# Transformer block: differential attention and ternary feed-forward with low-rank term

A Trainium2 kernel in raw Bass, and a series of changes to it. Each change is traced through the code, then its result is given.

The kernel normalises the input in 512-row chunks, projects it to queries, keys and values, and stages these through DRAM scratch. A loop over 64 pairs (8 batches, 8 head pairs each) takes 16 slots a pair: PE writes scores into PSUM banks 0 to 3, ACT exponentiates them into a four-slot buffer `pr`, PE multiplies them with the values into banks 4 and 5, and DVE adds them up in `acc` for the softmax sums. Post-processing of up to three earlier pairs (sums, norm, output projection, residual in `xr`) is woven into the same loop, with bank 7 shared by several of its steps. The feed-forward part then runs on rows reloaded into `x2`. Each engine has its own program, and counting semaphores alone order the engines and the DMAs.

## The inputs

The reference program's inputs, by name, type and shape:

~~~text
L0_attn_x: float32 [8, 1024, 512]
L0_attn_w_qkv: float32 [512, 1536]
L0_attn_wo: float32 [512, 512]
L0_attn_lambda_q1: float32 [32]
L0_attn_lambda_q2: float32 [32]
L0_attn_lambda_k1: float32 [32]
L0_attn_lambda_k2: float32 [32]
L0_attn_norm_w: float32 [16, 32]
L0_ffn_fast_b: float32 [16, 16]
L0_ffn_w_fc: float32 [2048, 512]
L0_ffn_w_proj: float32 [512, 2048]
L0_ffn_u: float32 [2048, 16]
L0_ffn_v: float32 [16, 512]
L0_ffn_gate: float32 []
~~~

## The kernel

This version passes the check below. Parts that the changes do not touch are left out, as marked.

~~~python
import numpy as np
import concourse.bass as bass
from concourse import mybir
from contextlib import ExitStack
F32 = mybir.dt.float32
FR = mybir.dt.float32r
BF16 = mybir.dt.bfloat16
I32 = mybir.dt.int32
ALU = mybir.AluOpType
ACT = mybir.ActivationFunctionType
AX = mybir.AxisListType
B, S, E, H, HD = 8, 1024, 512, 16, 32
HID, RANK = 2048, 16
NP = H // 2
G = 16 * NP
SCALE = float(1.0 / np.sqrt(np.float32(HD)))
LAMBDA_INIT = 0.8
SAFE, TINY = 41.0, 2.0 ** -10
RING, NPB = 2, 4
NPAIR = B * NP
NSLOT = 16 * NPAIR
NC = 2 * B
NB2 = B * S // 512
TILES = (0, 4, 1, 5, 2, 6, 3, 7)
PIECES = {0: (0, 0, 6), 1: (0, 6, 12), 2: (1, 0, 8), 3: (1, 8, 12), 4: (2, 0, 6), 5: (2, 6, 12)}
STG = 8
ROWS = 50
def n_half(gg, c):
    return 2 * gg + c + 1
def n_add(P, j, t):
    return (2 * P + j) * 7 + max(t, 1)
def sum_bank(P, j):
    return 3 if 2 * P + j == 2 * NPAIR - 1 else 7
def tile_of(m):
    return 2 * m if m < 4 else 2 * (m - 4) + 1
def turned(P):
    return min(12 + P // 4 * 4 + (0, 0, 2, 3)[P % 4], 4 * NC)
def turn_at(P, d):
    C, r = P // 4 + 3, P % 4
    if C >= NC or r == 0:
        return None
    if d == 6:
        return C, r, 4
    if d == 2 and r == 1:
        return C, 0, 5
    return None
def build(nc, x, wqkv, wo, lq1, lq2, lk1, lk2, norm_w, fast_b, w_fc, w_proj, u, v, gate, out):
    x2d = nc.dram_tensor("x2_scratch", [B * S, E], F32, kind="Internal").ap()
    qsc = nc.dram_tensor("q_scratch", [2, 4, 8, 3, 16, S], F32, kind="Internal").ap()
    ksc = nc.dram_tensor("k_scratch", [2, 4, 8, 3, 16, S], F32, kind="Internal").ap()
    vsc = nc.dram_tensor("v_scratch", [2, NP, 128, 8, 64], F32, kind="Internal").ap()
    out_rows = out.rearrange("b s e -> (b s) e")
    with ExitStack() as top:
        ps = top.enter_context(nc.psum_tensor("ps", [128, 8, 512], F32))
        def sem(name):
            return top.enter_context(nc.semaphore(name))
        def sbuf(ctx, name, shape, dt=F32):
            return ctx.enter_context(nc.sbuf_tensor(name, shape, dt))
# ... lines 59 to 114 left out
        pr = sbuf(g1, "pr", [128, NPB, 2, 2, 512])
        acc = sbuf(g1, "acc", [128, 2, 2 * S])
        qst = sbuf(g1, "qst", [128, RING, 2, S], FR)
        kst = sbuf(g1, "kst", [128, RING, 2, S], FR)
# ... lines 119 to 162 left out
        s_sum, s_rln, s_rex, s_pt, s_ot, s_osq, s_rms, s_rmln, s_rmex, s_on, s_tr, s_oth, s_otl, s_owo, s_x2v = (
            sem(n) for n in ("s_sum", "s_rln", "s_rex", "s_pt", "s_ot", "s_osq", "s_rms", "s_rmln", "s_rmex", "s_on",
                             "s_tr", "s_oth", "s_otl", "s_owo", "s_x2v"))
        s_scl, s_lru = sem("s_scl"), sem("s_lru")
        s_abs, s_tern, s_ttr, s_tt, s_w2p, s_w2a, s_w2v, s_vta, s_vtv, s_prow = (
# ... lines 168 to 171 left out
        def stage(Q):
            return stp[:, Q % STG] if Q < 16 else stg[:, Q % 2]
        def stored(e, Q):
            if Q < 16:
                e.wait_ge(s_stp[Q % STG], 48 * (Q // STG + 1))
            else:
                e.wait_ge(s_stg[Q % 2], 48 * (Q // 2 - 7))
# ... lines 179 to 183 left out
        def x_chunk(C):
            return x[C // 2, (C % 2) * 512:(C % 2) * 512 + 512, :].rearrange("(t p) e -> p t e", p=128)
        def wf_part(i, a):
            sc, col = (scf, 4 * i + a) if i < 4 else (scp, i - 4)
            return sc, col, slice(a * 512, a * 512 + 512)
        def gpsimd_program(e):
            e.memset(ident[:], 0.0).then_inc(s_pool, 1)
# ... lines 191 to 207 left out
        def sync_x(e, C):
            if C:
                e.wait_ge(s_xt, 4 * C)
            e.dma_start(xin[:], x_chunk(C)).then_inc(s_x, 16)
# ... lines 212 to 223 left out
        def sync_store_v(e, b, c, st):
            t, V = 4 * c + st, (2 * b + c) * 4 + st
            e.wait_ge(s_v, V + 1)
            if b >= 2 and t in (0, 4):
                last = (b - 1) * NP - 1
                for r in range(RING):
                    e.wait_ge((s_vb if t else s_va)[r], 16 * ((last - 1 + (last - 1 + r) % 2) // 2 + 1))
            e.dma_start(vsc[b % 2, :, :, t, :].rearrange("q p d -> p q d"),
                        vsg[:, V % 2, :].rearrange("p (q d) -> p q d", q=NP)).then_inc(s_vsg[V % 2], 16)
        def sync_store(e, T):
            C, i = divmod(T, 12)
            if i < 8:
                sync_store_qk(e, C // 2, C % 2, i)
            else:
                sync_store_v(e, C // 2, C % 2, i - 8)
        def sync_load_qk(e, P):
            b, q = divmod(P, NP)
            r, tile, s0 = P % RING, q // 2, 4 * (q % 2)
            for m in (tile, tile + 4):
                stored(e, 2 * b * 8 + tile_of(m))
                stored(e, (2 * b + 1) * 8 + tile_of(m))
            if P >= RING:
                e.wait_ge(s_sc, n_half(16 * (P - RING) + 15, 1))
                e.wait_ge(s_shift[r], 64 * (P // RING))
            else:
                e.wait_ge(s_cst, 5)
            for dst, sc in ((qst, qsc), (kst, ksc)):
                for hh in range(2):
                    e.dma_start(dst[64 * hh:64 * hh + 48, r, :, :].bitcast(F32),
                                sc[b % 2, tile, s0 + 2 * hh:s0 + 2 * hh + 2].rearrange("j c d s -> (c d) j s")) \
                        .then_inc(s_ring[r], 16)
        def sync_load_v(e, P, half):
            b, q = divmod(P, NP)
            r, t0 = P % RING, 4 * half
            V = (2 * b + half) * 4 + 3
            e.wait_ge(s_vsg[1], 16 * (V // 2 + 1))
            e.wait_ge(s_vsg[0], 16 * ((V - 1) // 2 + 1))
            if P >= RING:
                e.wait_ge(s_pv, 16 * (P - RING) + 16)
            e.dma_start(vst[:, r, t0:t0 + 4, :], vsc[b % 2, q, :, t0:t0 + 4, :]).then_inc((s_vb if half else s_va)[r], 16)
        def sync_shift(e, P):
            r = P % RING
            e.wait_ge(s_gdve, 34 * (P + 1))
            e.wait_ge(s_flv, 6 * (P // NP + 1))
            if P >= RING:
                e.wait_ge(s_sc, n_half(16 * (P - RING) + 15, 1))
            for hh in range(2):
                for c in range(2):
                    row = 64 * hh + 48 + c
                    e.dma_start(qst[row:row + 1, r, :, :].bitcast(F32).rearrange("o j (st i) -> o (j st) i", i=128),
                                mh[16 * hh:16 * hh + 16, c, :].bitcast(F32)).then_inc(s_shift[r], 16)
        def sync_weights(e, i):
            if i >= 2:
                e.wait_ge(s_tern, 4 * (i - 1))
            else:
                e.wait_ge(s_tile, 24 * B)
            dst = wf[:, i % 2, :].rearrange("p (t e) -> p t e", t=4) if i < 4 else wf[:, i % 2, :]
            e.dma_start(dst, wsrc[i]).then_inc(s_wf[i % 2], 16)
        def sync_low_rank(e):
            for r in range(2):
                e.wait_ge(s_vsg[r], 16 * 2 * NC)
            e.dma_start(us[:], u.rearrange("(t p) r -> p t r", p=128)).then_inc(s_u, 16)
            e.wait_ge(s_pool, 9)
            for t8 in range(8):
                e.dma_start(fba[16 * t8:16 * t8 + 16, :].rearrange("p (q c) -> p q c", q=4)[:, :, 0:16], fb4) \
                    .then_inc(s_fb, 16)
            for q4 in range(4):
                e.dma_start(vrep[32 * q4:32 * q4 + 16, :], v).then_inc(s_fb, 16)
        def sync_post(e, X, d):
            if not 0 <= X < NPAIR:
                return
            b, p = divmod(X, NP)
            if d == 13:
                if X:
                    e.wait_ge(s_x2, 16 * X)
                e.dma_start(xr[:], x[b].rearrange("(d g) e -> g d e", g=32)[4 * p:4 * p + 4]).then_inc(s_xr, 16)
            if d == 16:
                e.wait_ge(s_x2v, X + 1)
                rows = x2d[b * S:(b + 1) * S, :].rearrange("(d g) e -> g d e", g=32)[4 * p:4 * p + 4]
                e.dma_start(rows, xr[:]).then_inc(s_x2, 16)
        def sync_posts(e, P, d):
            for a in range(3, 0, -1):
                sync_post(e, P - a, 8 * (a - 1) + d)
        def sync_rows(e, n):
            e.wait_ge(s_x2, 16 * NP * (n // 2 + 1))
            if n >= 2:
                e.wait_ge(s_res, 4 * (n - 1))
            else:
                e.wait_ge(s_pv, NSLOT - 3 + n)
                e.wait_ge(s_add, n_add(NPAIR - 1, 1, 4 + n))
            e.dma_start(x2[:, n % 2, :, :], x2d[n * 512:(n + 1) * 512, :].rearrange("(t p) e -> p t e", p=128)) \
                .then_inc(s_x2l[n % 2], 16)
        def sync_out(e, n, rt):
            e.wait_ge(s_res, 4 * n + rt + 1)
            rows = n * 512 + rt * 128
            e.dma_start(out_rows[rows:rows + 128, :], fo[:, rt, :]).then_inc(s_out[rt], 16)
        def sync_program(e):
            e.dma_start(gatec, gate.partition_broadcast(128)).then_inc(s_small, 16)
            sync_x(e, 0)
            for k in range(4):
                e.dma_start(wst[:, k, :], wqk[:, k, :]).then_inc(s_w[k], 16)
            for i, l in enumerate((lq1, lk1, lq2, lk2)):
                e.dma_start(lam[:, i, :], l.partition_broadcast(128)).then_inc(s_small, 16)
            for i in range(4):
                e.dma_start(nw[32 * i:32 * i + 32, :], nwr[i // 2], allow_slow_non_contiguous=True) \
# ... lines 329 to 340 left out
            for P in range(NPAIR):
                w, more = P // 4, 3 * P + 24 < 24 * B
                for d in range(8):
                    if d == 0 and P + 1 < NPAIR:
                        sync_load_qk(e, P + 1)
                    if d == 6 and P + 1 < NPAIR:
                        sync_shift(e, P + 1)
                    if d in (2, 4, 6) and more:
                        sync_store(e, 3 * P + 24 + d // 2 - 1)
                    if d in (2, 7) and P + 1 < NPAIR:
                        sync_load_v(e, P + 1, d // 7)
                    if d == 7 and P % 4 == 3 and w + 4 < NC:
                        sync_x(e, w + 4)
                    if d == 7 and P == NPAIR - NP - 1:
                        sync_weights(e, 0)
                        sync_weights(e, 1)
                    if d == 1 and P == NPAIR - NP:
                        sync_low_rank(e)
                    if d == 7 and NPAIR - NP <= P < NPAIR - 2:
                        sync_weights(e, P - (NPAIR - NP) + 2)
                    sync_posts(e, P, d)
            sync_post(e, NPAIR - 3, 16)
            sync_rows(e, 0)
            sync_post(e, NPAIR - 2, 13)
            sync_rows(e, 1)
            sync_post(e, NPAIR - 2, 16)
            sync_post(e, NPAIR - 1, 13)
            sync_post(e, NPAIR - 1, 16)
            for n in range(NB2):
                if n:
                    for rt in range(4):
                        sync_out(e, n - 1, rt)
                    if n + 1 < NB2:
                        sync_rows(e, n + 1)
            for rt in range(4):
                sync_out(e, NB2 - 1, rt)
            for rt in range(4):
                e.wait_ge(s_out[rt], 16 * NB2)
        def pe_turn(e, C, k, bk):
            e.wait_ge(s_lnv, 16 * (C + 1))
            for st in range(4):
                t = e.transpose(ps[:, bk, st * 128:(st + 1) * 128], xin[:, st, k * 128:(k + 1) * 128], ident[:])
            t.then_inc(s_xt, 1)
        def tile_read(e, T):
            C, i = divmod(T, 12)
            if i < 8:
                e.wait_ge(s_ql, 8 * C + i + 1)
            else:
                e.wait_ge(s_v, 4 * C + i - 7)
        def pe_tile(e, T, bk, n0, n1):
            C, i = divmod(T, 12)
            if n0 == 0 and T == 0:
                e.wait_ge(s_wl, 4)
            for n in range(n0, n1):
# ... lines 395 to 399 left out
                if i < 8:
                    m0 = TILES[i] * 128
                    t = e.matmul(ps[:, bk, :], w[:, k, m0:m0 + 128], xx[:, k, :], start=(n == 0), stop=(n == 11))
                else:
                    st = i - 8
                    t = e.matmul(ps[:, bk, :], xx[:, k, st * 128:(st + 1) * 128], w[:, k, 2 * E:3 * E],
                                 start=(n == 0), stop=(n == 11))
            if n1 == 12:
                t.then_inc(s_tile, 1)
        def pe_flag(e, b, n):
            if n == 0:
                e.wait_ge(s_flv, 6 * b + 2)
                if b:
                    e.wait_ge(s_rln, 2 * (b * NP - 1))
                else:
                    e.wait_ge(s_xtl, 12)
                e.matmul(ps[0:8, 7, 0:4], ind[:], nmx[:, 24:28], start=True, stop=True).then_inc(s_flp, 1)
            else:
                e.wait_ge(s_flv, 6 * b + 4)
                e.matmul(ps[0:1, 7, 8:9], nfl[0:8, 4:5], ones[0:8, 0:1], start=True, stop=True).then_inc(s_flp, 1)
        def load_flag(e, b):
            e.wait_ge(s_flv, 6 * b + 5)
            return e.value_load(fl[0:1, 0:1], min_val=0, max_val=8)
        def pe_shift(e, flag, P):
            r, base_pe, base_dve = P % RING, 33 * P, 34 * P
            with e.If(flag > 0):
                e.wait_ge(s_ring[r], 64 * (P // RING + 1))
                if P:
                    e.wait_ge(s_exp, n_half(16 * (P - 1) + 11, 0))
                else:
                    e.wait_ge(s_v, 8)
# ... lines 431 to 444 left out
        def pe_score(e, P, k, c):
# ... lines 446 to 449 left out
            if gg:
                e.wait_ge(s_exp, n_half(gg - 1, c))
            elif c == 0:
                e.wait_ge(s_ql, 16)
                e.wait_ge(s_v, 8)
            for hh in range(2):
                rows = slice(64 * hh, 64 * hh + ROWS)
                ins = e.matmul(ps[:, 2 * c + hh, :], kst[rows, r, j, t * 128:(t + 1) * 128],
                               qst[rows, r, j, c * 512:(c + 1) * 512], start=True, stop=True)
            ins.then_inc(s_sc, 1)
        def pe_pv(e, gg):
            P, k = divmod(gg, 16)
            j, t, r, sl = k // 8, k % 8, P % RING, gg % NPB
            e.wait_ge(s_exp, n_half(gg, 1))
            if k == 0:
                e.wait_ge(s_va[r], 16 * (P // RING + 1))
            if k == 4:
                e.wait_ge(s_vb[r], 16 * (P // RING + 1))
            if t == 0:
# ... lines 469 to 471 left out
                    e.wait_ge(s_xtl, 12)
                if j == 0:
                    e.wait_ge(s_xtl, turned(P))
                    if P >= 2:
                        e.wait_ge(s_otl, P - 1)
                elif P:
                    e.wait_ge(s_rmln, P)
            for hh in range(2):
                for c in range(2):
                    c4 = 2 * hh + c
                    ins = e.matmul(ps[32 * c4:32 * c4 + 32, 4 + j, :], vst[:, r, t, 32 * hh:32 * hh + 32],
                                   pr[:, sl, c, hh, :], start=(t == 0), stop=(t == 7), skip_group_check=True)
            ins.then_inc(s_pv, 1)
        def pe_sum(e, X, j):
            e.wait_ge(s_add, n_add(X, j, 7))
            bk = sum_bank(X, j)
            if bk == 3:
                e.wait_ge(s_exp, 2 * NSLOT)
            elif j == 0:
                e.wait_ge(s_rln, 2 * X)
                e.wait_ge(s_flv, 6 * min((X + 1) // NP + 1, B) - 1)
            else:
                e.wait_ge(s_rln, 2 * X + 1)
                if X >= 2:
                    e.wait_ge(s_x2v, X - 1)
            for hh in range(2):
                for c in range(2):
                    c4 = 2 * hh + c
                    t = e.matmul(ps[32 * c4:32 * c4 + 32, bk, :], ones[:], acc[:, j, (2 * c + hh) * 512:(2 * c + hh + 1) * 512],
                                 start=True, stop=True, skip_group_check=True)
            t.then_inc(s_sum, 1)
        def pe_post(e, X, d):
            if not 0 <= X < NPAIR:
                return
            if d == 3:
                e.wait_ge(s_osq, X + 1)
                e.wait_ge(s_pt, 2 * X + 2)
                e.wait_ge(s_xtl, min(turned(X + 1) + (X % 4 == 0), 4 * NC))
                for n in range(2):
                    c = slice(n * 256, n * 256 + 256)
                    t = e.matmul(ps[:, 5, c], blk[:], sq[:, c], start=(n == 0), stop=True, skip_group_check=True)
                t.then_inc(s_rms, 1)
            if d == 7:
                e.wait_ge(s_on, X + 1)
                e.wait_ge(s_pt, min(2 * X + 3, 2 * NPAIR))
                e.wait_ge(s_xtl, turned(X + 2))
                if X:
                    e.wait_ge(s_otl, X)
                for kk in range(4):
                    t = e.transpose(ps[:, 4, kk * 128:(kk + 1) * 128], on[:, kk * 128:(kk + 1) * 128], ident[:])
                t.then_inc(s_tr, 1)
            if d in (14, 15):
                if d == 14:
                    e.wait_ge(s_otl, X + 1)
                    e.wait_ge(s_rln, 2 * X + 5 if X < NPAIR - 2 else 2 * NPAIR - (X == NPAIR - 2))
                    e.wait_ge(s_wol, 1)
                    if X == NPAIR - 1:
                        e.wait_ge(s_yl, 4)
                    if X:
                        e.wait_ge(s_x2v, X)
                for kk in range(2 * d - 28, 2 * d - 26):
                    for i, (o_, w_) in enumerate(((oth, woh), (oth, wol), (otl, woh))):
                        t = e.matmul(ps[:, 7, :], o_[:, kk, :], w_[:, kk, :], start=(kk == 0 and i == 0),
                                     stop=(kk == 3 and i == 2))
                if d == 15:
                    t.then_inc(s_owo, 1)
        def pe_posts(e, P, d):
            for a in range(3, 0, -1):
                pe_post(e, P - a, 8 * (a - 1) + d)
        def pe_up(e, n, i):
            bf, uu = n % 2, n * 16 + i
            bk = 4 + uu % 2
            if uu >= 2:
                e.wait_ge(s_rb, uu - 1)
            elif uu == 0:
                e.wait_ge(s_otl, NPAIR)
                e.wait_ge(s_w2v, 6)
# ... lines 549 to 553 left out
            for k in range(4):
                for y_ in (yh, yl):
                    e.matmul(ps[:, bk, :], tT[:, k, i * 128:(i + 1) * 128], y_[:, bf, k, :], start=(m == 0), stop=False)
                    m += 1
            if i == 0:
                e.wait_ge(s_za, 2 * (n + 1))
                e.wait_ge(s_zv, 2 * (n + 1))
            e.matmul(ps[:, bk, :], w2s[:, i * 128:(i + 1) * 128], zt[:, bf, :], start=False, stop=True) \
                .then_inc(s_up, 1)
        def pe_down(e, n, i):
# ... lines 564 to 580 left out
        def pe_turn_rows(e, n, k):
            bk = 6 + k % 2
            e.wait_ge(s_lnv, 16 * (2 * B + n + 1))
            if k >= 2:
                e.wait_ge(s_yl, 4 * n + k - 1)
            elif n:
                e.wait_ge(s_zv, 2 * n)
                e.wait_ge(s_za, 2 * n)
                e.wait_ge(s_yl, 4 * n)
            else:
                e.wait_ge(s_tt, 32)
                e.wait_ge(s_rln, 2 * NPAIR)
            for st in range(4):
                t = e.transpose(ps[:, bk, st * 128:(st + 1) * 128], xn[:, st, k * 128:(k + 1) * 128], ident[:])
            t.then_inc(s_yt, 1)
        def pe_low_rank(e, n):
            e.wait_ge(s_yl, 4 * (n + 1))
            if n == 0:
                e.wait_ge(s_vtv, 2)
            i = 0
            for k in range(4):
                for y_ in (yh, yl):
                    t = e.matmul(ps[:, 6, :], vth[:, k, :], y_[:, n % 2, k, :], start=(i == 0), stop=(i == 7))
                    i += 1
            t.then_inc(s_zp, 1)
        def pe_ternary(e, i, m):
            u4 = 4 * i + m
            e.wait_ge(s_tern, u4 + 1)
            if u4:
                e.wait_ge(s_tt, u4)
            else:
                tile_read(e, 24 * B - 1)
            for k in range(4):
                t = e.transpose(ps[:, 6, k * 128:(k + 1) * 128], tt[:, (4 * m + k) * 128:(4 * m + k + 1) * 128], ident[:])
            t.then_inc(s_ttr, 1)
        def pe_low_rank_factors(e):
            e.wait_ge(s_exp, 2 * NSLOT)
            e.wait_ge(s_w2v, 1)
            for g in range(2):
                t = e.transpose(ps[:, 1, g * 128:(g + 1) * 128], us[:, 8 * g:8 * g + 8, :].rearrange("p t r -> p (t r)"),
                                ident[:])
            t.then_inc(s_w2p, 1)
            e.wait_ge(s_fb, 16 * 12)
            for k in range(4):
                t = e.transpose(ps[:, 0, k * 128:(k + 1) * 128], vrep[:, k * 128:(k + 1) * 128], ident[:])
            t.then_inc(s_w2p, 1)
        def pe_low_rank_weights(e, n):
            bk = 2 + n % 2
            e.wait_ge(s_w2v, 2 if n < 2 else n + 1)
            if n == 1:
                e.wait_ge(s_rln, 2 * NPAIR)
            for t4 in range(4):
                i = 4 * n + t4
                t = e.matmul(ps[:, bk, t4 * 128:(t4 + 1) * 128], fbm[:, i % 8, :], ut[:, i // 8, :], start=True,
                             stop=True)
            t.then_inc(s_w2p, 1)
        def pe_row_scales(e):
            e.wait_ge(s_pool, 10)
            e.wait_ge(s_prow, 1)
            e.wait_ge(s_w2v, 2)
            e.matmul(ps[:, 1, :], on1[:], dg[:].rearrange("p a n -> p (a n)"), start=True, stop=True) \
                .then_inc(s_w2p, 1)
        def tensor_program(e):
            e.wait_ge(s_pool, 7)
            for k in range(4):
                pe_turn(e, 0, k, k)
# ... lines 647 to 663 left out
            for P in range(NPAIR):
                q = P % NP
                for d in range(8):
# ... lines 667 to 680 left out
                    if d in PIECES and 3 * P + 24 < 24 * B:
                        a, n0, n1 = PIECES[d]
                        T = 24 + 3 * P + a
# ... lines 684 to 700 left out
                    if last and d < 2 and P > NPAIR - NP:
                        pe_ternary(e, P - (NPAIR - NP) - 1, d + 2)
                    if d == 5 and P + 1 < NPAIR:
                        pe_shift(e, flag, P + 1)
                    pe_score(e, P, k + 1, 1)
                    if gg + 2 < NSLOT:
                        pe_score(e, (gg + 2) // 16, (gg + 2) % 16, 0)
            pe_pv(e, NSLOT - 3)
            pe_pv(e, NSLOT - 2)
            pe_ternary(e, 7, 2)
            pe_pv(e, NSLOT - 1)
            pe_ternary(e, 7, 3)
            pe_post(e, NPAIR - 2, 14)
            pe_post(e, NPAIR - 2, 15)
            pe_low_rank_factors(e)
            pe_sum(e, NPAIR - 1, 1)
            pe_low_rank_weights(e, 0)
            pe_low_rank_weights(e, 1)
            pe_row_scales(e)
            pe_post(e, NPAIR - 1, 3)
            pe_low_rank_weights(e, 2)
            pe_low_rank_weights(e, 3)
            for k in range(4):
                pe_turn_rows(e, 0, k)
            pe_post(e, NPAIR - 1, 7)
            pe_low_rank(e, 0)
            for n in range(NB2):
                for i in range(16):
                    pe_up(e, n, i)
                    if i:
                        pe_down(e, n, i - 1)
                    elif n:
                        pe_down(e, n - 1, 15)
                    if n == 0 and i == 1:
# ... lines 735 to 742 left out
        def act_ln(e, C, mv_, ln_, rs_):
            e.wait_ge(s_lnv, 16 * C + 8)
            e.activation(ln_[:, 0:4], mv_[:, :, 1], ACT.Ln, bias=eps5).then_inc(s_lna, 1)
            e.wait_ge(s_lna, 2 * C + 1)
            e.activation(rs_[:, 0:4], ln_[:, 0:4], ACT.Exp, scale=-0.5).then_inc(s_lna, 1)
        def act_turn(e, C, k, bk):
            e.wait_ge(s_xt, 4 * C + k + 1)
            if C >= 2 and k == 0:
                e.wait_ge(s_tile, 12 * (C - 1))
            e.activation(xth[:, C % 2, k, :], ps[:, bk, :], ACT.Copy).then_inc(s_xth, 1)
        def act_tile(e, T, bk):
            C, i = divmod(T, 12)
            e.wait_ge(s_tile, T + 1)
            if i < 8:
                Q = C * 8 + i
                if Q < 16:
                    if Q == 0:
                        e.wait_ge(s_wl, 4)
                    if Q >= STG:
                        stored(e, Q - STG)
                        e.wait_ge(s_qx, Q - STG + 1)
                elif Q >= 18:
                    stored(e, Q - 2)
                    e.wait_ge(s_qx, Q - 1)
                e.activation(stage(Q)[:, 0, :], ps[:, bk, :], ACT.Copy).then_inc(s_qh, 1)
            else:
                V = 4 * C + i - 8
                if V >= 2:
                    e.wait_ge(s_vsg[V % 2], 16 * (V // 2))
                e.activation(vsg[:, V % 2, :], ps[:, bk, :], ACT.Copy, scale=TINY).then_inc(s_v, 1)
        def act_exp(e, P, k, c):
            gg = 16 * P + k
            sl = gg % NPB
            e.wait_ge(s_sc, n_half(gg, c))
            if c == 0:
                if gg >= NPB:
                    f = gg - NPB
                    e.wait_ge(s_pv, f + 1)
                    e.wait_ge(s_add, n_add(f // 16, (f // 8) % 2, f % 8))
                else:
                    for Q in range(2 * gg, 2 * gg + 2):
                        stored(e, 8 + Q)
                        e.wait_ge(s_qx, 8 + Q + 1)
            e.activation(pr[:, sl, c, :, :], ps[:, 2 * c:2 * c + 2, :], ACT.Exp, scale=SCALE).then_inc(s_exp, 1)
        def act_sum_ln(e, X, j):
            e.wait_ge(s_sum, 2 * X + j + 1)
            if X:
                e.wait_ge(s_ot, X)
            e.activation(rl[:, j, :], ps[:, sum_bank(X, j), :], ACT.Ln, scale=TINY).then_inc(s_rln, 1)
        def act_sum_exp(e, X, j):
            e.wait_ge(s_rln, 2 * X + j + 1)
            e.activation(rl[:, j, :], rl[:, j, :], ACT.Exp, scale=-1.0).then_inc(s_rex, 1)
        def act_post(e, X, d, half):
            if not 0 <= X < NPAIR:
                return
            if d == 1 and half == 0:
                act_sum_ln(e, X, 1)
                act_sum_exp(e, X, 1)
            if d == 2 and half == 0:
                e.wait_ge(s_ot, X + 1)
                if X:
                    e.wait_ge(s_on, X)
                e.activation(sq[:], ot[:], ACT.Square).then_inc(s_osq, 1)
            if d == 4 and half == 0:
                e.wait_ge(s_rms, X + 1)
                e.activation(sq[:], ps[:, 5, :], ACT.Ln, bias=eps6, scale=1.0 / HD).then_inc(s_rmln, 1)
            if d == 4 and half == 1:
                e.wait_ge(s_rmln, X + 1)
                e.activation(sq[:], sq[:], ACT.Exp, scale=-0.5).then_inc(s_rmex, 1)
            if d == 7 and half == 1:
                e.wait_ge(s_tr, X + 1)
# ... lines 814 to 816 left out
        def act_posts(e, P, d, half):
            for a in range(3, 0, -1):
                act_post(e, P - a, 8 * (a - 1) + d, half)
        def act_magnitudes(e, i, a):
            e.wait_ge(s_wf[i % 2], 16 * (i // 2 + 1))
            if i:
                e.wait_ge(s_tern, 4 * i)
            cs = wf_part(i, a)[2]
            total = scf[:, 3, 4 * i + a:4 * i + a + 1] if i < 4 else scq[:, i - 4, a:a + 1]
            e.activation(ta[:, cs], wf[:, i % 2, cs], ACT.Abs, accum_out=total).then_inc(s_abs, 1)
# ... lines 827 to 836 left out
        def act_turn_rows(e, n, k):
            e.wait_ge(s_yt, 4 * n + k + 1)
            if n >= 2 and k == 0:
                e.wait_ge(s_up, 16 * (n - 1))
            e.activation(yh[:, n % 2, k, :], ps[:, 6 + k % 2, :], ACT.Copy).then_inc(s_yh, 1)
        def act_low_rank(e, n):
            e.wait_ge(s_zp, n + 1)
            if n >= 2:
                e.wait_ge(s_up, 16 * (n - 1))
            e.activation(zt[0:64, n % 2, :], ps[0:64, 6, :], ACT.Copy).then_inc(s_za, 1)
            if n:
                e.wait_ge(s_zv, 2 * n)
            e.activation(zq[64:96, :], ps[64:96, 6, :], ACT.Copy).then_inc(s_za, 1)
# ... lines 850 to 938 left out
        def wait_down(e, uu):
            n, i = divmod(uu, 16)
            if i == 15:
                e.wait_ge(s_dfin, 4 * n + 4)
            else:
                e.wait_ge(s_dn, 15 * n + i + 1)
        def dve_stats(e, C, i, xin_, st_):
            e.bn_stats(st_[:, i, :], xin_[:, i, :]).then_inc(s_lnv, 1)
        def dve_gather(e, C, st_, mv_):
            for i in range(4):
                e.wait_ge(s_lnv, 16 * C + i + 1)
                e.bn_aggr(mv_[:, i, :], st_[:, i, :]).then_inc(s_lnv, 1)
# ... lines 951 to 961 left out
        def dve_apply(e, C, i, xin_, xout_, mv_, rs_):
            e.wait_ge(s_lnv, 16 * C + 12)
            e.tensor_scalar(xout_[:, i, :], xin_[:, i, :], mv_[:, i, 0:1], rs_[:, 8 + i:9 + i], ALU.subtract, ALU.mult) \
                .then_inc(s_lnv, 1)
        def dve_ln_step(e, C, n):
# ... lines 967 to 981 left out
            elif n > 6:
                if n == 7 and C > 2 * B:
                    e.wait_ge(s_yt, 4 * (C - 2 * B))
                dve_apply(e, C, n - 7, xi, xo, mv_, rs_)
        def dve_turn(e, C, k, bk):
            e.wait_ge(s_xth, 4 * C + k + 1)
            e.tensor_tensor(xtl[:, C % 2, k, :], ps[:, bk, :], xth[:, C % 2, k, :], ALU.subtract).then_inc(s_xtl, 1)
        def dve_low(e, T, bk):
            C, i = divmod(T, 12)
            if i < 8:
                Q = C * 8 + i
                e.wait_ge(s_qh, Q + 1)
                e.tensor_tensor(stage(Q)[:, 1, :], ps[:, bk, :], stage(Q)[:, 0, :], ALU.subtract).then_inc(s_ql, 1)
        def dve_bound(e, T):
            C, i = divmod(T, 12)
            if i < 8:
                Q, col = C * 8 + i, (C % 2) * 8 + TILES[i]
                e.wait_ge(s_qh, Q + 1)
                if C >= 2 and i == 0:
                    e.wait_ge(s_flv, 6 * (C // 2 - 1) + 2)
                e.tensor_reduce(nmx[:, col:col + 1], stage(Q)[:, 0, :], AX.X, ALU.max, apply_absolute_value=True) \
                    .then_inc(s_qx, 1)
# ... lines 1004 to 1022 left out
        def dve_shift(e, flag, P):
            base_pe, base_dve = 33 * P, 34 * P
            with e.If(flag > 0):
                e.wait_ge(s_flv, 6 * (P // NP + 1))
                if P:
                    e.wait_ge(s_shift[(P - 1) % 2], 64 * ((P - 1) // 2 + 1))
                for i in range(32):
                    e.wait_ge(s_gpe, base_pe + i + 1)
                    e.tensor_reduce(mx[:, i:i + 1], ps[:, 2 * (i % 2):2 * (i % 2) + 2, :], AX.XY, ALU.max) \
                        .then_inc(s_gdve, 1)
                e.wait_ge(s_gpe, base_pe + 33)
                e.tensor_scalar(mh[:, 0, :], ps[0:32, 0, 0:128], -1.0, None, ALU.mult).then_inc(s_gdve, 1)
                e.wait_ge(s_gdve, base_dve + 33)
                e.scalar_tensor_tensor(out=mh[:, 1, :], in0=ps[0:32, 0, 0:128], scalar=-1.0, in1=mh[:, 0, :], op0=ALU.mult,
                                       op1=ALU.subtract).then_inc(s_gdve, 1)
            with e.Else():
                e.sem_inc(s_gdve, 34)
        def dve_add(e, P, k):
# ... lines 1041 to 1043 left out
            sl = gg % NPB
            e.wait_ge(s_exp, n_half(gg, 1))
            new = pr[:, sl].rearrange("p c h n -> p (c h n)")
            if t == 1:
# ... lines 1048 to 1052 left out
            else:
                e.wait_ge(s_add, n_add(P, j, t - 1))
                old = acc[:, j, :]
            e.tensor_tensor(acc[:, j, :], old, new, ALU.add).then_inc(s_add, 1)
        def dve_post(e, X, d, half):
            if not 0 <= X < NPAIR:
                return
            p = X % NP
            if d == 1 and half == 0:
                e.wait_ge(s_rex, 2 * X + 2)
                e.wait_ge(s_pv, 16 * X + 16)
                if X:
                    e.wait_ge(s_osq, X)
                    e.wait_ge(s_on, X)
                e.scalar_tensor_tensor(out=ot[:], in0=ps[:, 5, :], scalar=neglam, in1=rl[:, 1, :], op0=ALU.mult,
                                       op1=ALU.mult).then_inc(s_pt, 1)
                e.wait_ge(s_pt, 2 * X + 2)
                e.tensor_tensor(ot[:], ot[:], rl[:, 0, :], ALU.add).then_inc(s_ot, 1)
            if d == 4 and half == 1:
                e.wait_ge(s_rmex, X + 1)
                if X:
                    e.wait_ge(s_tr, X)
                else:
                    e.wait_ge(s_lamv, 7)
                e.scalar_tensor_tensor(out=on[:], in0=ot[:], scalar=nw[:, p:p + 1], in1=sq[:], op0=ALU.mult,
                                       op1=ALU.mult).then_inc(s_on, 1)
            if d == 7 and half == 1:
                e.wait_ge(s_oth, X + 1)
                e.tensor_tensor(otl[:], ps[:, 4, :].rearrange("p (k n) -> p k n", k=4), oth[:], ALU.subtract) \
                    .then_inc(s_otl, 1)
            if d == 16 and half == 0:
                e.wait_ge(s_owo, X + 1)
                e.wait_ge(s_xr, 16 * (X + 1))
                e.tensor_tensor(xr[:], ps[:, 7, :], xr[:], ALU.add).then_inc(s_x2v, 1)
        def dve_posts(e, P, d, half):
            for a in range(3, 0, -1):
                dve_post(e, P - a, 8 * (a - 1) + d, half)
        def dve_sum(e, X):
            e.wait_ge(s_rex, 2 * X + 1)
            e.wait_ge(s_pv, 16 * X + 8)
            e.tensor_tensor(rl[:, 0, :], ps[:, 4, :], rl[:, 0, :], ALU.mult).then_inc(s_pt, 1)
        def n_scale(i):
            return 7 * i + max(i - 4, 0)
# ... lines 1096 to 1113 left out
        def dve_ternary(e, i, a):
            sc, col, cs = wf_part(i, a)
            if i:
                e.wait_ge(s_ttr, 4 * i)
            e.wait_ge(s_scl, n_scale(i + 1) - 3 + a)
            e.scalar_tensor_tensor(out=tt[:, cs], in0=wf[:, i % 2, cs], scalar=sc[:, 1, col:col + 1], in1=ta[:, cs],
                                   op0=ALU.is_gt, op1=ALU.subtract).then_inc(s_tern, 1)
# ... lines 1121 to 1131 left out
        def dve_low_rank_weights(e, n):
            e.wait_ge(s_w2a, n + 1)
            rw, cols = slice(32, 64), slice(n * 512, (n + 1) * 512)
            e.tensor_tensor(w2s[rw, cols], ps[rw, 2 + n % 2, :], w2s[rw, cols], ALU.subtract).then_inc(s_w2v, 1)
        def vector_program(e):
            e.memset(blk[:], 0.0).then_inc(s_cst, 1)
            e.memset(ones[:], 1.0).then_inc(s_cst, 1)
            e.memset(mx[:], 0.0).then_inc(s_cst, 1)
            for hh in range(2):
                e.memset(kst[64 * hh + 32:64 * hh + 64, :, :, :].bitcast(F32), 1.0).then_inc(s_cst, 1)
            e.wait_ge(s_cst, 1)
            for i in range(4):
                e.memset(blk[32 * i:32 * i + 32, 32 * i:32 * i + 32], 1.0).then_inc(s_cst, 1)
            for n in range(5):
                dve_ln_step(e, 0, n)
# ... lines 1147 to 1186 left out
            for P in range(NPAIR):
                w, q, more = P // 4, P % NP, 3 * P + 24 < 24 * B
                for d in range(8):
                    for half in range(2):
# ... lines 1191 to 1203 left out
                            dve_flag(e, P // NP + 1, d - 1)
                        tile = P - (NPAIR - NP)
                        if tile >= 0 and (d, half) == (4, 0):
                            dve_ternary_scale(e, tile)
                        if tile >= 0 and (d, half) in ((5, 1), (6, 0)):
                            for a in range(2):
                                dve_ternary(e, tile, 2 * (d - 5) + a)
                        if tile == 6 and (d, half) == (0, 0):
                            dve_low_rank_u(e)
                        dve_add(e, P, 2 * d + half)
                        if q == NP - 1 and P + 1 < NPAIR and (d, half) == (4, 0):
                            flag = load_flag(e, P // NP + 1)
                        if P + 1 < NPAIR and (d, half) == (5, 0):
                            dve_shift(e, flag, P + 1)
            dve_post(e, NPAIR - 3, 16, 0)
            e.wait_ge(s_fb, 16 * 12)
            e.wait_ge(s_pv, NSLOT)
            for t8 in range(8):
                e.tensor_scalar(fbm[:, t8, :], fba[:], ind[:, t8:t8 + 1], None, ALU.mult)
            e.wait_ge(s_w2p, 1)
            e.wait_ge(s_sum, 2 * NPAIR)
            e.tensor_copy(ut[:].rearrange("p g n -> p (g n)"), ps[:, 1, 0:256]).then_inc(s_w2v, 1)
            for n in range(4):
                ins = e.tensor_scalar(dg[:, n, :], ident[:], scp[:, 0, n:n + 1], None, ALU.mult)
            ins.then_inc(s_prow, 1)
            dve_post(e, NPAIR - 1, 1, 0)
            dve_post(e, NPAIR - 2, 16, 0)
            e.wait_ge(s_vta, 1)
            low = slice(96, 128)
            e.tensor_tensor(vth[:, :, low], ps[:, 0, :].rearrange("p (k n) -> p k n", k=4)[:, :, low], vtl[:, :, low],
                            ALU.subtract).then_inc(s_vtv, 2)
            dve_low_rank_weights(e, 0)
            dve_low_rank_weights(e, 1)
            e.wait_ge(s_w2p, 5)
            e.tensor_copy(prow[:], ps[:, 1, :]).then_inc(s_prow, 1)
            for n in range(5):
                dve_ln_step(e, 2 * B, n)
            dve_low_rank_weights(e, 2)
            dve_low_rank_weights(e, 3)
            dve_post(e, NPAIR - 1, 4, 1)
            for n in range(6, 11):
                dve_ln_step(e, 2 * B, n)
            for k in range(4):
                dve_turn_rows(e, 0, k)
            dve_post(e, NPAIR - 1, 7, 1)
            dve_low_rank(e, 0)
            for n in range(NB2):
                for i in range(16):
# ... lines 1252 to 1259 left out
                    if n == 0 and i == 2:
                        dve_post(e, NPAIR - 1, 16, 0)
                    if i == 0 and n:
                        for rt in range(4):
# ... lines 1264 to 1279 left out
        def dve_turn_rows(e, n, k):
            e.wait_ge(s_yh, 4 * n + k + 1)
            e.tensor_tensor(yl[:, n % 2, k, :], ps[:, 6 + k % 2, :], yh[:, n % 2, k, :], ALU.subtract).then_inc(s_yl, 1)
        def dve_low_rank(e, n):
            e.wait_ge(s_za, 2 * (n + 1))
            e.tensor_tensor(zt[64:96, n % 2, :], ps[64:96, 6, :], zq[64:96, :], ALU.subtract).then_inc(s_zv, 1)
            e.tensor_copy(zt[96:128, n % 2, :], ps[96:128, 6, :]).then_inc(s_zv, 1)
        def dve_finish(e, n, rt):
            e.wait_ge(s_dfin, 4 * n + rt + 1)
            if n:
                e.wait_ge(s_out[rt], 16 * n)
            else:
                e.wait_ge(s_owo, NPAIR)
            e.tensor_tensor(fo[:, rt, :], ps[:, rt, :], prow[:], ALU.mult).then_inc(s_fo, 1)
        def dve_residual(e, n, rt):
            e.wait_ge(s_fo, 4 * n + rt + 1)
            e.tensor_tensor(fo[:, rt, :], fo[:, rt, :], x2[:, n % 2, rt, :], ALU.add).then_inc(s_res, 1)
# ... lines 1297 to 1302 left out
_INS = ['L0_attn_x', 'L0_attn_w_qkv', 'L0_attn_wo', 'L0_attn_lambda_q1', 'L0_attn_lambda_q2', 'L0_attn_lambda_k1',
        'L0_attn_lambda_k2', 'L0_attn_norm_w', 'L0_ffn_fast_b', 'L0_ffn_w_fc', 'L0_ffn_w_proj', 'L0_ffn_u', 'L0_ffn_v',
        'L0_ffn_gate']
_OUTS = [((B, S, E), 'float32')]
def kernel(**inputs):
# ... lines 1308 to 1313 left out
    for name in _INS:
        a = _np.ascontiguousarray(inputs[name])
        arrays[f"in_{name}_dram"] = a
        args.append(nc.dram_tensor(f"in_{name}_dram", a.shape, _mybir.dt.from_np(a.dtype), kind="ExternalInput").ap())
    for i, (shape, dtype) in enumerate(_OUTS):
        dt = _mybir.dt.from_np(_np.dtype(dtype))
        args.append(nc.dram_tensor(f"out_{i}_dram", shape, dt, kind="ExternalOutput").ap())
# ... lines 1321 to 1325 left out
~~~

## The check

Each version is built for the chip and then run in the instruction-level simulator with its race detector on. The run must end, and the outputs must be finite and agree with the reference within bounds. A version can fail by a data race (a PSUM bank conflict among them), a semaphore race, a deadlock, NaN or inf, wrong values, a read of memory that it has not written, or a refusal by the build. The simulator fills memory that was never written with NaN and refuses most reads of bytes that still belong to an earlier tile.

## Change 1, to the kernel above

~~~diff
--- before.py
+++ after.py
@@ -29,8 +29,6 @@
     return 2 * gg + c + 1
 def n_add(P, j, t):
     return (2 * P + j) * 7 + max(t, 1)
-def sum_bank(P, j):
-    return 3 if 2 * P + j == 2 * NPAIR - 1 else 7
 def tile_of(m):
     return 2 * m if m < 4 else 2 * (m - 4) + 1
 def turned(P):
@@ -309,8 +307,8 @@
             if n >= 2:
                 e.wait_ge(s_res, 4 * (n - 1))
             else:
-                e.wait_ge(s_pv, NSLOT - 3 + n)
-                e.wait_ge(s_add, n_add(NPAIR - 1, 1, 4 + n))
+                e.wait_ge(s_pv, NSLOT)
+                e.wait_ge(s_add, n_add(NPAIR - 1, 1, 7))
             e.dma_start(x2[:, n % 2, :, :], x2d[n * 512:(n + 1) * 512, :].rearrange("(t p) e -> p t e", p=128)) \
                 .then_inc(s_x2l[n % 2], 16)
         def sync_out(e, n, rt):
@@ -360,8 +358,8 @@
                         sync_weights(e, P - (NPAIR - NP) + 2)
                     sync_posts(e, P, d)
             sync_post(e, NPAIR - 3, 16)
+            sync_post(e, NPAIR - 2, 13)
             sync_rows(e, 0)
-            sync_post(e, NPAIR - 2, 13)
             sync_rows(e, 1)
             sync_post(e, NPAIR - 2, 16)
             sync_post(e, NPAIR - 1, 13)
@@ -484,10 +482,7 @@
             ins.then_inc(s_pv, 1)
         def pe_sum(e, X, j):
             e.wait_ge(s_add, n_add(X, j, 7))
-            bk = sum_bank(X, j)
-            if bk == 3:
-                e.wait_ge(s_exp, 2 * NSLOT)
-            elif j == 0:
+            if j == 0:
                 e.wait_ge(s_rln, 2 * X)
                 e.wait_ge(s_flv, 6 * min((X + 1) // NP + 1, B) - 1)
             else:
@@ -497,7 +492,7 @@
             for hh in range(2):
                 for c in range(2):
                     c4 = 2 * hh + c
-                    t = e.matmul(ps[32 * c4:32 * c4 + 32, bk, :], ones[:], acc[:, j, (2 * c + hh) * 512:(2 * c + hh + 1) * 512],
+                    t = e.matmul(ps[32 * c4:32 * c4 + 32, 7, :], ones[:], acc[:, j, (2 * c + hh) * 512:(2 * c + hh + 1) * 512],
                                  start=True, stop=True, skip_group_check=True)
             t.then_inc(s_sum, 1)
         def pe_post(e, X, d):
@@ -627,8 +622,6 @@
         def pe_low_rank_weights(e, n):
             bk = 2 + n % 2
             e.wait_ge(s_w2v, 2 if n < 2 else n + 1)
-            if n == 1:
-                e.wait_ge(s_rln, 2 * NPAIR)
             for t4 in range(4):
                 i = 4 * n + t4
                 t = e.matmul(ps[:, bk, t4 * 128:(t4 + 1) * 128], fbm[:, i % 8, :], ut[:, i // 8, :], start=True,
@@ -713,6 +706,7 @@
             pe_post(e, NPAIR - 2, 14)
             pe_post(e, NPAIR - 2, 15)
             pe_low_rank_factors(e)
+            e.wait_ge(s_x2v, NPAIR - 1)
             pe_sum(e, NPAIR - 1, 1)
             pe_low_rank_weights(e, 0)
             pe_low_rank_weights(e, 1)
@@ -788,7 +782,7 @@
             e.wait_ge(s_sum, 2 * X + j + 1)
             if X:
                 e.wait_ge(s_ot, X)
-            e.activation(rl[:, j, :], ps[:, sum_bank(X, j), :], ACT.Ln, scale=TINY).then_inc(s_rln, 1)
+            e.activation(rl[:, j, :], ps[:, 7, :], ACT.Ln, scale=TINY).then_inc(s_rln, 1)
         def act_sum_exp(e, X, j):
             e.wait_ge(s_rln, 2 * X + j + 1)
             e.activation(rl[:, j, :], rl[:, j, :], ACT.Exp, scale=-1.0).then_inc(s_rex, 1)
@@ -1216,6 +1210,7 @@
                         if P + 1 < NPAIR and (d, half) == (5, 0):
                             dve_shift(e, flag, P + 1)
             dve_post(e, NPAIR - 3, 16, 0)
+            dve_post(e, NPAIR - 2, 16, 0)
             e.wait_ge(s_fb, 16 * 12)
             e.wait_ge(s_pv, NSLOT)
             for t8 in range(8):
@@ -1227,7 +1222,6 @@
                 ins = e.tensor_scalar(dg[:, n, :], ident[:], scp[:, 0, n:n + 1], None, ALU.mult)
             ins.then_inc(s_prow, 1)
             dve_post(e, NPAIR - 1, 1, 0)
-            dve_post(e, NPAIR - 2, 16, 0)
             e.wait_ge(s_vta, 1)
             low = slice(96, 128)
             e.tensor_tensor(vth[:, :, low], ps[:, 0, :].rearrange("p (k n) -> p k n", k=4)[:, :, low], vtl[:, :, low],
~~~

The change puts the last pair's second softmax sum in bank 7, drops `sum_bank`, waits on `s_x2v` before the final `pe_sum`, moves the second-to-last pair's residual add and `xr` load earlier, and raises the first `sync_rows` waits. Two things are to be checked: whether bank 7 is fully read before that `pe_sum` writes it, and whether the reordered waits form no cycle among the engines.

Before the final `pe_sum`, bank 7 holds pair 63's first sum, pair 61's projection and then pair 62's projection. `pe_post` for X = 62 waits for `s_rln` at `2 * NPAIR - (X == NPAIR - 2)` = 127, so ACT's Ln of that sum is over before the projection is written. `dve_post(e, NPAIR - 2, 16, 0)` reads the projection and raises `s_x2v` to 63. The branch inside `pe_sum` asks only for X - 1 = 62, but `e.wait_ge(s_x2v, NPAIR - 1)` asks for 63, so the bank is read out. `pe_turn_rows`, which writes bank 7 later, waits for `s_rln` at 128. `pe_low_rank_weights` can drop its own wait for that count: bank 3 now takes no sum, and `pe_low_rank_factors` has waited for `s_exp` at 2048, after the last `act_exp` read of that bank.

That DVE call needs `s_owo` at 63 and `s_xr` at 1008. PE raises `s_owo` in `pe_post` at d = 15, ahead of its new wait. SP loads `xr` once `s_x2` reaches 992, pair 61's store, and only then enters `sync_rows`, whose 1024 and 896 come from `pe_pv(e, NSLOT - 1)` and the last `dve_add`. DVE waits for `s_w2p` and for `s_sum` at 128 after the moved call. Projection, residual, sum and `tensor_copy` follow in one direction.

Verdict: it passes the check.

Result: the version passed the check.

## Change 2, to the kernel above

~~~diff
--- before.py
+++ after.py
@@ -627,8 +627,6 @@
         def pe_low_rank_weights(e, n):
             bk = 2 + n % 2
             e.wait_ge(s_w2v, 2 if n < 2 else n + 1)
-            if n == 1:
-                e.wait_ge(s_rln, 2 * NPAIR)
             for t4 in range(4):
                 i = 4 * n + t4
                 t = e.matmul(ps[:, bk, t4 * 128:(t4 + 1) * 128], fbm[:, i % 8, :], ut[:, i // 8, :], start=True,
~~~

The change removes the wait on `s_rln` that `pe_low_rank_weights` made before its second group of matmuls. Two things are to be checked: whether every earlier reader of bank 3, `act_sum_ln` included, has finished before those matmuls write it, and whether the remaining wait on `s_w2v` also orders the writes of bank 2 after that bank's last read.

For X = 63, j = 1, `sum_bank` returns 3, so the last `pe_sum` writes bank 3 and raises `s_sum` to 128. That count releases ACT and DVE. ACT's `act_sum_ln` reads all 512 columns of bank 3 and then raises `s_rln` to 128. DVE's `e.tensor_copy(ut[:]...` reads bank 1 and raises `s_w2v` to 2.

`pe_low_rank_weights(e, 1)` has `bk = 2 + n % 2` = 3 and now waits only for `s_w2v` at 2. That count shows that the sum's matmuls are complete and that DVE has copied; it says nothing of ACT, which has only been allowed to start. PE's earlier waits in the tail see `s_rln` at no more than 127. The matmuls into bank 3 and the Ln read of bank 3 are therefore unordered, in all four quadrants.

Bank 2 is in order: its group n = 0 follows `e.wait_ge(s_exp, 2 * NSLOT)`, which covers the last `act_exp` read, and n = 2 waits for `s_w2v` at 3, after `dve_low_rank_weights(e, 0)`. The unordered pair on bank 3 is a data race.

Verdict: it fails with a data race.

Result: the version failed with a data race.

~~~text
PsumBankConflict: PSUM bank conflict (core 0): PE WRITE(ps) and the earlier Activation READ(ps) both use PSUM bank 3, partitions 0-31, and nothing orders them: the earlier instruction is Activation instruction #2913 and engine PE is only synchronized with Activation instructions through #2911. Two engines may not access one 2048-byte PSUM bank within the same 32-partition quadrant at the same time, reads included and whether or not their bytes overlap (here partitions 0-127 on Activation and 0-127 on PE): the bank is one single-ported RAM per partition and the hardware does not arbitrate. On trn2 the NEFF runs to completion and NRT reports TRAINIUM_NC_ERROR_TYPE_PSUM_COLLISION (NRT_EXEC_COMPLETED_WITH_ERR, code 1004), a colliding read can return corrupted data and a colliding Activation or DVE write is mostly dropped; measured for every pairing of a PE write, an Activation read or write and a DVE read or write in one block, clean across quadrants and across banks. Order the two with a semaphore wait, or put them on different banks. (neuron-cc's scheduler fences such pairs, in a pass concourse does not run; Tile serializes the accesses to each PSUM bank.)
[cut]
~~~

## Change 3, to the kernel above

~~~diff
--- before.py
+++ after.py
@@ -246,7 +246,7 @@
                 e.wait_ge(s_sc, n_half(16 * (P - RING) + 15, 1))
                 e.wait_ge(s_shift[r], 64 * (P // RING))
             else:
-                e.wait_ge(s_cst, 5)
+                e.wait_ge(s_cst, 4)
             for dst, sc in ((qst, qsc), (kst, ksc)):
                 for hh in range(2):
                     e.dma_start(dst[64 * hh:64 * hh + 48, r, :, :].bitcast(F32),
@@ -354,7 +354,7 @@
                     if d == 7 and P == NPAIR - NP - 1:
                         sync_weights(e, 0)
                         sync_weights(e, 1)
-                    if d == 1 and P == NPAIR - NP:
+                    if d == 1 and P == NPAIR - NP + 1:
                         sync_low_rank(e)
                     if d == 7 and NPAIR - NP <= P < NPAIR - 2:
                         sync_weights(e, P - (NPAIR - NP) + 2)
~~~

The change lowers the `s_cst` count that the first `sync_load_qk` calls wait for from 5 to 4, and issues `sync_low_rank` one pair later. Two things are to be checked: whether `us`, `fba` and `vrep` still arrive before their readers without a circular wait, and whether both memsets of `kst` are complete before the loads write the rows they share.

`sync_low_rank` keeps its waits and its counts: `s_fb` still ends at 12 × 16 = 192, which `pe_low_rank_factors` and DVE's tail wait for before `vrep` and `fba` are used. By its name `dve_low_rank_u`, whose body is left out, is the first to want `us`; it is called at `tile == 6`, pair 62. The issue moves from pair 56 to pair 57. Ahead of it in SP's order stand waits fed by pairs up to 57, such as `sync_weights(e, 2)` on `s_tern` at 4, from tile 0. None of those needs the three buffers, so no circle forms. The last V stores go out at pair 55, which brings each `s_vsg` to 512.

The `s_cst` increments run `blk`, `ones`, `mx`, then the two `kst` memsets. A count of 4 proves the first `kst` memset but not the second, whose rows 96 to 127 overlap the loaded rows 64 to 111. `sync_load_qk` also calls `stored`, however. A stage is filled by `act_tile` after `s_tile`, and PE makes tiles only after `pe_turn` saw `s_lnv` at 16. DVE, a strict FIFO, raises `s_lnv` after the memsets, so both are complete.

Verdict: it passes the check.

Result: the version passed the check.

## Change 4, on top of change 1

~~~diff
--- before.py
+++ after.py
@@ -307,8 +307,8 @@
             if n >= 2:
                 e.wait_ge(s_res, 4 * (n - 1))
             else:
-                e.wait_ge(s_pv, NSLOT)
-                e.wait_ge(s_add, n_add(NPAIR - 1, 1, 7))
+                e.wait_ge(s_pv, NSLOT - 3 + n)
+                e.wait_ge(s_add, n_add(NPAIR - 1, 1, 4 + n))
             e.dma_start(x2[:, n % 2, :, :], x2d[n * 512:(n + 1) * 512, :].rearrange("(t p) e -> p t e", p=128)) \
                 .then_inc(s_x2l[n % 2], 16)
         def sync_out(e, n, rt):
~~~

The change lowers the `s_pv` and `s_add` counts that the first two `sync_rows` calls wait for, giving each call its own threshold. Two things are to be checked: whether the `s_pv` count covers the last `pe_pv` read of whatever lies under that half of `x2`, and whether the `s_add` count covers the last `dve_add` access to the same bytes.

`pe_pv` raises `s_pv` once per slot index `gg`, so `NSLOT - 3 + n` = 1021 + n means that `gg` = 1020 + n has been read. With `sl = gg % NPB`, that index is the last to use slot n of `pr`: 1020 is slot 0 and 1021 is slot 1. One slot is 2 · 2 · 512 fp32, 8 KiB a partition, and one half of `x2` is 4 · 512 fp32, the same 8 KiB. The lines that place `x2` are left out; if half n covers slot n, the reads of slots 2 and 3 by indices 1022 and 1023 touch neither. The printed kernel, which passes, sets these counts before the same loads over the same buffers.

`n_add(NPAIR - 1, 1, 4 + n)` is 893 + n, the add with t = 4 + n, which is again `gg` = 1020 + n. `act_exp` asks for exactly this pair of counts before it refills a slot, and no index 1024 exists, so ACT does not write slot n again.

Both thresholds are below the totals 1024 and 896, so SP is released no later than in the version it starts from, and no wait is added.

Verdict: it passes the check.

Result: the version passed the check.

## Change 5, to the kernel above

~~~diff
--- before.py
+++ after.py
@@ -309,8 +309,8 @@
             if n >= 2:
                 e.wait_ge(s_res, 4 * (n - 1))
             else:
-                e.wait_ge(s_pv, NSLOT - 3 + n)
-                e.wait_ge(s_add, n_add(NPAIR - 1, 1, 4 + n))
+                e.wait_ge(s_pv, NSLOT)
+                e.wait_ge(s_add, n_add(NPAIR - 1, 1, 7))
             e.dma_start(x2[:, n % 2, :, :], x2d[n * 512:(n + 1) * 512, :].rearrange("(t p) e -> p t e", p=128)) \
                 .then_inc(s_x2l[n % 2], 16)
         def sync_out(e, n, rt):
~~~

The change makes the first two `sync_rows` calls wait for the final counts of `s_pv` and `s_add` instead of slightly earlier ones. Two things are to be checked: whether those counts are reached without the `xr` load queued behind the first call, and whether every access to the memory under `x2` is finished when the loads start.

SP meets `sync_rows(e, 0)` before `sync_post(e, NPAIR - 2, 13)`, so the `xr` load for pair 62 now stands behind `s_pv` at 1024 and `s_add` at 896. The only consumer of that load is `dve_post` for X = 62 at d = 16, which waits for `s_xr` at 1008. On DVE that call comes after the whole pair loop, hence after the last `dve_add`. On PE, `pe_pv(e, NSLOT - 1)` precedes `pe_post(e, NPAIR - 2, 14)`, and the ternary transpose in front of it waits for `s_tern`, fed from inside the loop, and for `s_tt`, which no printed line ties to `xr`. Both totals are reached without the load. `pe_sum` for X = 63 does not ask for `s_x2v`: its j = 1 call takes the branch for bank 3, which waits for `s_exp` at 2048.

`s_pv` rises once in each of 1024 `pe_pv` calls, and `n_add(NPAIR - 1, 1, 7)` = 127 · 7 + 7 = 896 is the last add. The former thresholds were 1021 and 1022, 893 and 894. The new ones imply them, so every order the loads had is kept, and the remaining value reads and adds are finished as well.

Verdict: it passes the check.

Result: the version passed the check.

## Change 6, to the kernel above

~~~diff
--- before.py
+++ after.py
@@ -360,8 +360,8 @@
                         sync_weights(e, P - (NPAIR - NP) + 2)
                     sync_posts(e, P, d)
             sync_post(e, NPAIR - 3, 16)
+            sync_post(e, NPAIR - 2, 13)
             sync_rows(e, 0)
-            sync_post(e, NPAIR - 2, 13)
             sync_rows(e, 1)
             sync_post(e, NPAIR - 2, 16)
             sync_post(e, NPAIR - 1, 13)
@@ -497,7 +497,7 @@
             for hh in range(2):
                 for c in range(2):
                     c4 = 2 * hh + c
-                    t = e.matmul(ps[32 * c4:32 * c4 + 32, bk, :], ones[:], acc[:, j, (2 * c + hh) * 512:(2 * c + hh + 1) * 512],
+                    t = e.matmul(ps[32 * c4:32 * c4 + 32, 7, :], ones[:], acc[:, j, (2 * c + hh) * 512:(2 * c + hh + 1) * 512],
                                  start=True, stop=True, skip_group_check=True)
             t.then_inc(s_sum, 1)
         def pe_post(e, X, d):
@@ -627,8 +627,6 @@
         def pe_low_rank_weights(e, n):
             bk = 2 + n % 2
             e.wait_ge(s_w2v, 2 if n < 2 else n + 1)
-            if n == 1:
-                e.wait_ge(s_rln, 2 * NPAIR)
             for t4 in range(4):
                 i = 4 * n + t4
                 t = e.matmul(ps[:, bk, t4 * 128:(t4 + 1) * 128], fbm[:, i % 8, :], ut[:, i // 8, :], start=True,
@@ -1216,6 +1214,7 @@
                         if P + 1 < NPAIR and (d, half) == (5, 0):
                             dve_shift(e, flag, P + 1)
             dve_post(e, NPAIR - 3, 16, 0)
+            dve_post(e, NPAIR - 2, 16, 0)
             e.wait_ge(s_fb, 16 * 12)
             e.wait_ge(s_pv, NSLOT)
             for t8 in range(8):
@@ -1227,7 +1226,6 @@
                 ins = e.tensor_scalar(dg[:, n, :], ident[:], scp[:, 0, n:n + 1], None, ALU.mult)
             ins.then_inc(s_prow, 1)
             dve_post(e, NPAIR - 1, 1, 0)
-            dve_post(e, NPAIR - 2, 16, 0)
             e.wait_ge(s_vta, 1)
             low = slice(96, 128)
             e.tensor_tensor(vth[:, :, low], ps[:, 0, :].rearrange("p (k n) -> p k n", k=4)[:, :, low], vtl[:, :, low],
~~~

The change makes `pe_sum` always write bank 7, removes an `s_rln` wait from `pe_low_rank_weights`, and moves the second-to-last pair's `xr` load and residual add earlier. Two things are to be checked: whether `act_sum_ln` reads the bank that `pe_sum` wrote for every pair, and whether the final `pe_sum` writes bank 7 only after `dve_post` has read it.

`pe_sum` still computes `bk = sum_bank(X, j)`, but its matmuls now name bank 7. `act_sum_ln` still reads `ps[:, sum_bank(X, j), :]`. For 127 of the 128 sums both are bank 7. For X = 63, j = 1 the reader takes bank 3, where no sum was written. Bank 3 still holds what `pe_score` left for c = 1, hh = 1 of the last slot: raw scores, of either sign. Ln of a negative score is NaN, so `rl[:, 1, :]` is filled with NaN wherever a score is below zero.

The second place is faulty too. With `bk` equal to 3, `pe_sum` takes the branch that waits only for `s_exp`, so nothing orders its write of bank 7 after the read in `dve_post(e, NPAIR - 2, 16, 0)`. That read must also await the store of pair 61 and the `xr` load behind it, while `act_sum_ln` waits only for `s_sum` at 128 and for `s_ot` at 63, raised inside the loop. The unguarded low-rank write of bank 3 needs `s_w2v` at 2, which DVE raises after that same read. The Ln of scores is met first.

Verdict: it produces NaN or inf.

Result: the version produced NaN or inf.

~~~text
NonfiniteError: dt.float32@ps_set+1536:[[4096, 128], [1, 512]]_acted has 32862 nan elements, 50.1434326171875%
~~~
